# Overlapping the last attention tile with the start of the FFN phase: SBUF layouts aligned across phases and the full phase barrier replaced by per-buffer events

A Trainium2 kernel in raw Bass for eight cores, reviewed for correctness before it was run.

## The reference

~~~python
import numpy as np
import jax
import jax.numpy as jnp
def _softmax(x, axis=-1):
    return jax.nn.softmax(x, axis=axis)
def _gelu(x):
    return jax.nn.gelu(x, approximate=True)
def _silu(x):
    return jax.nn.silu(x)
def _sigmoid(x):
    return jax.nn.sigmoid(x)
def _layernorm(x, axis=-1, eps=1e-5):
    m = jnp.mean(x, axis=axis, keepdims=True)
    v = jnp.var(x, axis=axis, keepdims=True)
    return (x - m) / jnp.sqrt(v + eps)
def _scatter_add(tgt, idx, src, axis=0):
    return tgt.at[idx].add(src)
def _segment_sum(src, seg, n):
    return jax.ops.segment_sum(src, seg, n)
kernel_name = 'mk_sandwich_d1_jaxref_1024_57324f'
def setup_inputs(seed: int = 0):
    np.random.seed(seed)
    _w = jnp.asarray
    def _L0_attn_setup():
        import jax, jax.numpy as jnp
        import numpy as np
        EMBED_DIM = 1024
        EXPAND_RATIO = 128
        B, N = (4, 2048)
        def _rmsnorm(x, w, eps=1e-06):
            return x * jax.lax.rsqrt(jnp.mean(x * x, axis=-1, keepdims=True) + eps) * w
        def _gla_scan(q, k, v, g):
            b, n, h, d = q.shape
            qs, ks_, vs, gs = (jnp.moveaxis(t, 1, 0) for t in (q, k, v, g))
            S0 = jnp.zeros((b, h, d, d), dtype=q.dtype)
            def step(S, inp):
                q_t, k_t, v_t, g_t = inp
                S = jnp.exp(g_t)[..., :, None] * S + k_t[..., :, None] * v_t[..., None, :]
                o_t = jnp.einsum('bhk,bhkv->bhv', q_t, S)
                return (S, o_t)
            _, outs = jax.lax.scan(step, S0, (qs, ks_, vs, gs))
            return jnp.moveaxis(outs, 0, 1)
        key = jax.random.key(seed)
        ks = jax.random.split(key, 6)
        std = 0.02
        d = EMBED_DIM
        return {'x': jax.random.normal(ks[0], (B, N, d), dtype=jnp.float32), 'Wq': jax.random.normal(ks[1], (d, d), dtype=jnp.float32) * std, 'Wk': jax.random.normal(ks[2], (d, d), dtype=jnp.float32) * std, 'Wv': jax.random.normal(ks[3], (d, d), dtype=jnp.float32) * std, 'Wo': jax.random.normal(ks[4], (d, d), dtype=jnp.float32) * std, 'norm_w': jnp.ones((d,), dtype=jnp.float32)}
    _L0_attn_in = _L0_attn_setup()
    def _L0_ffn_setup():
        import jax, jax.numpy as jnp
        import numpy as np
        DIM = 1024
        def _reference_tuple_inner(x, W_r, W_k, W_v, mu_r, mu_k):
            B, T, C = x.shape
            x_prev = jnp.concatenate([jnp.zeros((B, 1, C), x.dtype), x[:, :-1, :]], axis=1)
            xr = mu_r * x + (1.0 - mu_r) * x_prev
            xk = mu_k * x + (1.0 - mu_k) * x_prev
            r = jax.nn.sigmoid(jnp.einsum('btc,dc->btd', xr, W_r))
            k = jnp.einsum('btc,dc->btd', xk, W_k)
            k_act = jnp.square(jax.nn.relu(k))
            out = r * jnp.einsum('btc,dc->btd', k_act, W_v)
            new_state = x[:, -1, :]
            return (out, new_state)
        key = jax.random.key(seed)
        ks = jax.random.split(key, 6)
        B, T, C = (8, 2048, DIM)
        x = jax.random.normal(ks[0], (B, T, C), dtype=jnp.float32)
        s = 1.0 / np.sqrt(C)
        W_r = jax.random.uniform(ks[1], (C, C), jnp.float32, -s, s)
        W_k = jax.random.uniform(ks[2], (C, C), jnp.float32, -s, s)
        W_v = jax.random.uniform(ks[3], (C, C), jnp.float32, -s, s)
        mu_r = jax.random.uniform(ks[4], (C,), jnp.float32)
        mu_k = jax.random.uniform(ks[5], (C,), jnp.float32)
        return {'x': x, 'W_r': W_r, 'W_k': W_k, 'W_v': W_v, 'mu_r': mu_r, 'mu_k': mu_k}
    _L0_ffn_in = _L0_ffn_setup()
    _d = {
        "L0_attn_x": _L0_attn_in["x"],
        "L0_attn_Wq": _L0_attn_in["Wq"],
        "L0_attn_Wk": _L0_attn_in["Wk"],
        "L0_attn_Wv": _L0_attn_in["Wv"],
        "L0_attn_Wo": _L0_attn_in["Wo"],
        "L0_attn_norm_w": _L0_attn_in["norm_w"],
        "L0_ffn_W_r": _L0_ffn_in["W_r"],
        "L0_ffn_W_k": _L0_ffn_in["W_k"],
        "L0_ffn_W_v": _L0_ffn_in["W_v"],
        "L0_ffn_mu_r": _L0_ffn_in["mu_r"],
        "L0_ffn_mu_k": _L0_ffn_in["mu_k"],
    }
    _x0 = _d["L0_attn_x"]
    _d["L0_attn_x"] = jax.random.normal(jax.random.fold_in(jax.random.key(seed), 1), (2, 16384, 1024), dtype=_x0.dtype)
    del _x0
    return _d
def reference(L0_attn_x, L0_attn_Wq, L0_attn_Wk, L0_attn_Wv, L0_attn_Wo, L0_attn_norm_w, L0_ffn_W_r, L0_ffn_W_k, L0_ffn_W_v, L0_ffn_mu_r, L0_ffn_mu_k):
    def _L0_attn_ref(x, Wq, Wk, Wv, Wo, norm_w):
        import jax, jax.numpy as jnp
        import numpy as np
        EMBED_DIM = 1024
        EXPAND_RATIO = 128
        B, N = (4, 2048)
        def _rmsnorm(x, w, eps=1e-06):
            return x * jax.lax.rsqrt(jnp.mean(x * x, axis=-1, keepdims=True) + eps) * w
        def _gla_scan(q, k, v, g):
            b, n, h, d = q.shape
            qs, ks_, vs, gs = (jnp.moveaxis(t, 1, 0) for t in (q, k, v, g))
            S0 = jnp.zeros((b, h, d, d), dtype=q.dtype)
            def step(S, inp):
                q_t, k_t, v_t, g_t = inp
                S = jnp.exp(g_t)[..., :, None] * S + k_t[..., :, None] * v_t[..., None, :]
                o_t = jnp.einsum('bhk,bhkv->bhv', q_t, S)
                return (S, o_t)
            _, outs = jax.lax.scan(step, S0, (qs, ks_, vs, gs))
            return jnp.moveaxis(outs, 0, 1)
        b, n, D = x.shape
        hd = EXPAND_RATIO
        h = D // hd
        q = jax.nn.silu(x @ Wq.T)
        f = jax.nn.sigmoid(x @ Wk.T)
        log_f = jax.nn.log_sigmoid(f)
        k = 1.0 - f
        v = x @ Wv.T
        def split_heads(t):
            return t.reshape(b, n, h, hd)
        out = _gla_scan(split_heads(q), split_heads(k), split_heads(v), split_heads(log_f))
        out = out.reshape(b, n, D)
        out = _rmsnorm(out, norm_w)
        return out @ Wo.T
    def _L0_ffn_ref(x, W_r, W_k, W_v, mu_r, mu_k):
        import jax, jax.numpy as jnp
        import numpy as np
        DIM = 1024
        def _reference_tuple_inner(x, W_r, W_k, W_v, mu_r, mu_k):
            B, T, C = x.shape
            x_prev = jnp.concatenate([jnp.zeros((B, 1, C), x.dtype), x[:, :-1, :]], axis=1)
            xr = mu_r * x + (1.0 - mu_r) * x_prev
            xk = mu_k * x + (1.0 - mu_k) * x_prev
            r = jax.nn.sigmoid(jnp.einsum('btc,dc->btd', xr, W_r))
            k = jnp.einsum('btc,dc->btd', xk, W_k)
            k_act = jnp.square(jax.nn.relu(k))
            out = r * jnp.einsum('btc,dc->btd', k_act, W_v)
            new_state = x[:, -1, :]
            return (out, new_state)
        return _reference_tuple_inner(x, W_r, W_k, W_v, mu_r, mu_k)[0]
    x = L0_attn_x
    x = x + _layernorm(_L0_attn_ref(_layernorm(x, axis=-1), L0_attn_Wq, L0_attn_Wk, L0_attn_Wv, L0_attn_Wo, L0_attn_norm_w), axis=-1)
    x = x + _layernorm(_L0_ffn_ref(_layernorm(x, axis=-1), L0_ffn_W_r, L0_ffn_W_k, L0_ffn_W_v, L0_ffn_mu_r, L0_ffn_mu_k), axis=-1)
    return x
~~~

## The kernel before

This version passed the check below.

Parts that the change does not touch are left out, as marked.

~~~python
import numpy as np
import concourse.bass as bass
import concourse.mybir as mybir
from concourse.bass_utils import run_bass_kernel_spmd
from contextlib import ExitStack
F32 = mybir.dt.float32
BF16 = mybir.dt.bfloat16
AF = mybir.ActivationFunctionType
ALU = mybir.AluOpType
D = 1024
NCH = 8
H = 8
HD = 128
CH = 128
TILE = 256
MSH = 44.0
EPS_LN = 1e-5
EPS_RMS = 1e-6
INV_D = 1.0 / D
E_MSH = float(np.exp(-MSH))
class Bld:
    ENGS = ("sync", "vector", "scalar", "gpsimd", "tensor")
    def __init__(self, nc, ctx, sem_names):
# ... lines 24 to 27 left out
        for name in sem_names:
            self.sem[name] = ctx.enter_context(nc.semaphore(name))
            self.cnt[name] = 0
        self.q = {e: [] for e in self.ENGS}
    def op(self, eng, fn, wait=(), inc=(), nop=False):
        wmax = {}
        for s, v in wait:
            if v > 0:
                wmax[s] = max(v, wmax.get(s, 0))
# ... lines 37 to 39 left out
        for s, k in inc:
            self.cnt[s] += k
            incs.append((self.sem[s], k))
            ev = (s, self.cnt[s])
        def closure(e, fn=fn, waits=waits, incs=tuple(incs), nop=nop):
            for sem, v in waits:
                e.wait_ge(sem, v)
# ... lines 47 to 52 left out
        return ev
    def wait(self, eng, *evs):
        wmax = {}
        for s, v in evs:
# ... lines 57 to 62 left out
        self.q[eng].append(closure)
    def flush(self):
        for e in self.ENGS:
            ops = self.q[e]
# ... lines 67 to 72 left out
            getattr(self.block, e)(body)
    def ev(self, s):
        return (s, self.cnt[s])
def build_program(tok, warm):
# ... lines 77 to 80 left out
    xN = nc.dram_tensor("xN", [tok, D], F32, kind="ExternalInput").ap()
    w_in = {nm: nc.dram_tensor(nm, [D, D], F32, kind="ExternalInput").ap()
            for nm in ("wqT", "wkT", "wvT", "woT", "wrT", "wk2T", "wv2T")}
    nwv = nc.dram_tensor("nwv", [128, NCH], F32, kind="ExternalInput").ap()
    murv = nc.dram_tensor("murv", [128, NCH], F32, kind="ExternalInput").ap()
    mukv = nc.dram_tensor("mukv", [128, NCH], F32, kind="ExternalInput").ap()
    identv = nc.dram_tensor("identv", [128, 128], F32, kind="ExternalInput").ap()
    mask4v = nc.dram_tensor("mask4v", [128, 512], BF16, kind="ExternalInput").ap()
    outN = nc.dram_tensor("outN", [tok - warm, D], F32, kind="ExternalOutput").ap()
    oh_scr = nc.dram_tensor("oh_scr", [nt * 128, NCH * TILE], BF16).ap()
    ol_scr = nc.dram_tensor("ol_scr", [nt * 128, NCH * TILE], BF16).ap()
    xNc = xN.rearrange("(n p) d -> p n d", p=128)
    outNc = outN.rearrange("(n p) d -> p n d", p=128)
    def o_dram(scr, p):
        return scr[p * 128:(p + 1) * 128, :].rearrange("p (c n) -> p c n", n=TILE)
    ctx = ExitStack()
# ... lines 97 to 99 left out
    def sb(stack, name, shape, dt):
        return stack.enter_context(nc.sbuf_tensor(name, shape, dt))
# ... lines 102 to 120 left out
    ring = [ctx.enter_context(nc.psum_tensor(f"ps{i}", [128, 512], F32)) for i in range(8)]
    def vop(fn, *waits, nop=False):
        return op("vector", fn, wait=[("V", C["V"])] + list(waits), inc=[("V", 1)], nop=nop)
    def sop(fn, *waits):
        return op("scalar", fn, wait=[("S", C["S"])] + list(waits), inc=[("S", 1)])
    def gop(fn, *waits):
        return op("gpsimd", fn, wait=[("G", C["G"])] + list(waits), inc=[("G", 1)])
    def dma(out, in_, sem, *waits):
        return op("sync", lambda e: e.dma_start(out=out, in_=in_), wait=waits, inc=[(sem, 16)])
    for t, val in ((onescb, 1.0), (b_p44, MSH), (b_m44, -MSH), (mhalf, -0.5)):
        vop(lambda e, t=t, val=val: e.memset(t[:], val), nop=True)
# ... lines 132 to 140 left out
    n_stage = [0]
    def stager(src_ap, dst_h, dst_l, home, done, scale_nw=False):
        srcc = src_ap.rearrange("(c p) n -> p c n", p=128)
        def load(ci):
# ... lines 145 to 161 left out
        for ci in range(NCH):
            i, evl = load(ci)
            yield
            split(ci, i, evl)
    def run(gens, n):
        for _ in range(n):
            while gens:
# ... lines 169 to 173 left out
    def tok_job(xh, xl, j, wh, wl, half, *waits):
# ... lines 175 to 178 left out
        for ci in range(NCH):
            for n, (xo, wo) in enumerate(((xh, wh), (xh, wl), (xl, wh))):
                first, last = ci == 0 and n == 0, ci == NCH - 1 and n == 2
                op("tensor", lambda e, xo=xo, wo=wo, ci=ci, first=first, last=last: e.matmul(
                    bank[:], xo[:, ci, js], wo[:, ci, hs], start=first, stop=last),
                   wait=wv if first else (), inc=[("T", 1)] if last else ())
        return i, bank, ev("T")
    def feat_job(wh, wl, xh, xl, i2, ts, *waits):
        i, bank = take()
        wv = list(waits) + ring_free[i]
        for k in range(2):
            ds = slice((2 * i2 + k) * 128, (2 * i2 + k + 1) * 128)
            os = slice(k * TILE + ts.start, k * TILE + ts.stop)
            for ci in range(NCH):
                for n, (wo, xo) in enumerate(((wh, xh), (wh, xl), (wl, xh))):
                    first = k == 0 and ci == 0 and n == 0
                    last = k == 1 and ci == NCH - 1 and n == 2
                    op("tensor", lambda e, xo=xo, wo=wo, ci=ci, os=os, ds=ds, first=first,
                       last=last: e.matmul(bank[:, os], wo[:, ci, ds], xo[:, ci, ts],
                                           start=first, stop=last),
                       wait=wv if first else (), inc=[("T", 1)] if last else ())
        return i, bank[:].rearrange("p (k n) -> p k n", n=TILE)[:, :, ts], ev("T")
    def abreast(jobs, evs):
        got = [take() for _ in jobs]
        for ci in range(NCH):
            for (parts, waits), (i, bank) in zip(jobs, got):
                for k, (cs, (sh, sl), (mh, ml)) in enumerate(parts):
                    for n, (so, mo) in enumerate(((sh, mh), (sh, ml), (sl, mh))):
# ... lines 207 to 211 left out
                        op("tensor", lambda e, cs=cs, so=so, mo=mo, ci=ci, bank=bank,
                           first=first, last=last: e.matmul(bank[:, cs], so(ci), mo(ci),
                                                            start=first, stop=last),
                           wait=wv, inc=[("T", 1)] if last else ())
                if ci == NCH - 1:
                    yield i, bank, ev("T")
    ab_free = [[] for _ in range(6)]
    v1_free = [[] for _ in range(6)]
    rs_free = [[] for _ in range(6)]
    def norm_cols(k, halves, waits, col=None):
        for h, src in enumerate(halves):
            vop(lambda e, src=src, h=h: e.bn_stats(st6[:, k, 6 * h:6 * h + 6], src), *waits[h])
        vop(lambda e: e.bn_aggr(mv[:, k, :], st6[:, k, :]))
        if col is None:
            ev1 = vop(lambda e: e.tensor_scalar_add(v1[:, k:k + 1], mv[:, k, 1:2], EPS_LN),
                      *v1_free[k])
            evp = gop(lambda e: e.tensor_tensor(aa[:, k:k + 1], v1[:, k:k + 1], mhalf[:],
                                                ALU.pow), ev1, ev_set, *ab_free[k])
            v1_free[k] = [evp]
        else:
            ev1 = vop(lambda e: e.tensor_scalar(v1[:, k:k + 1], mv[:, k, 1:2],
                                                rr2c[:, col:col + 1], EPS_LN,
                                                ALU.mult, ALU.add), *v1_free[k])
            evp = gop(lambda e: e.tensor_tensor(rs[:, k:k + 1], v1[:, k:k + 1], mhalf[:],
                                                ALU.pow), ev1, *rs_free[k])
            v1_free[k] = [evp]
            evp = vop(lambda e: e.tensor_tensor(aa[:, k:k + 1], rs[:, k:k + 1],
                                                rrc[:, col:col + 1], ALU.mult),
                      evp, *ab_free[k])
            rs_free[k] = [evp]
        return vop(lambda e: e.tensor_scalar(bb[:, k:k + 1], mv[:, k, 0:1], aa[:, k:k + 1], -1.0,
                                             ALU.mult, ALU.mult), evp, *ab_free[k])
    ctxA = ExitStack()
    wA = {}
    for nm in ("wk", "wq", "wv"):
        wA[nm + "h"] = sb(ctxA, nm + "h", [128, NCH, D], BF16)
        wA[nm + "l"] = sb(ctxA, nm + "l", [128, NCH, D], BF16)
    xt = sb(ctxA, "xt", [128, 2, D], F32)
    lnh = [sb(ctxA, f"lnh{i}", [128, NCH, TILE], BF16) for i in range(2)]
    lnl = [sb(ctxA, f"lnl{i}", [128, NCH, TILE], BF16) for i in range(2)]
    kf = sb(ctxA, "kf", [128, H, TILE], F32)
    qs = sb(ctxA, "qs", [128, H, TILE], F32)
    gb = sb(ctxA, "gb", [128, H, TILE], F32)
    ebq = sb(ctxA, "ebq", [128, H, CH], F32)
    ebk = sb(ctxA, "ebk", [128, H, CH], F32)
    pl = sb(ctxA, "pl", [128, H], F32)
    qt_h = sb(ctxA, "qt_h", [128, 2, H, CH], BF16)
    qt_l = sb(ctxA, "qt_l", [128, 2, H, CH], BF16)
    kt_h = sb(ctxA, "kt_h", [128, 2, H, CH], BF16)
    kt_l = sb(ctxA, "kt_l", [128, 2, H, CH], BF16)
    vt_h = sb(ctxA, "vt_h", [128, 3, H, HD], BF16)
    vt_l = sb(ctxA, "vt_l", [128, 3, H, HD], BF16)
    with ExitStack() as early:
        sb(early, "kx_h0", [128, H, CH], BF16)
        slots.append(sb(early, "wst2", [128, D], F32)[:])
        sb(early, "kx_l0", [128, H, CH], BF16)
        slots.append(sb(early, "wst3", [128, D], F32)[:])
        with ExitStack() as first:
            xt0 = sb(first, "xt0", [128, 1, D], F32)
        kf0 = sb(early, "kf0", [128, H, CH], F32)
        qs0 = sb(early, "qs0", [128, H, CH], F32)
        gb0 = sb(early, "gb0", [128, H, CH], F32)
        lnh0 = sb(early, "lnh_0", [128, NCH, CH], BF16)
        lnl0 = sb(early, "lnl_0", [128, NCH, CH], BF16)
    kx_h = sb(ctxA, "kx_h", [128, 3, H, CH], BF16)
    kx_l = sb(ctxA, "kx_l", [128, 3, H, CH], BF16)
    A_h = sb(ctxA, "A_h", [128, 2, 512], BF16)
    A_l = sb(ctxA, "A_l", [128, 2, 512], BF16)
    Ax_h = sb(ctxA, "Ax_h", [128, 2, 512], BF16)
    Ax_l = sb(ctxA, "Ax_l", [128, 2, 512], BF16)
    os_h = sb(ctxA, "os_h", [128, H, TILE], BF16)
    os_l = sb(ctxA, "os_l", [128, H, TILE], BF16)
# ... lines 284 to 288 left out
    def half_of(p):
        return (1,) if p == 0 else (0, 1)
    def span_of(p):
        return slice(128, 256) if p == 0 else slice(0, TILE)
    def own(p, j=None):
        if p == 0:
            return kf0, qs0, gb0, slice(0, CH)
        return kf, qs, gb, slice(0, TILE) if j is None else slice(j * CH, (j + 1) * CH)
    def ln_of(p, j=None):
        if p == 0:
            return lnh0, lnl0, slice(0, CH)
        js = slice(0, TILE) if j is None else slice(j * CH, (j + 1) * CH)
        return lnh[p % 2], lnl[p % 2], js
    def x_of(p, j):
        return xt0[:, 0, :] if p == 0 else xt[:, j, :]
    def load_x(p):
        if p == 0:
            at["x_ld"] = dma(xt0[:], xNc[:, 0:1, :], "LX0")
        else:
            at["x_ld"] = dma(xt[:], xNc[:, 2 * p - 1:2 * p + 1, :], "LX", *at["xt"])
    ln_ab = {}
    def ln_stats(p):
        for j in half_of(p):
            xj = x_of(p, j)
            k = j if p else 4
            ln_ab[p, j] = norm_cols(k, [xj[:, 0:512], xj[:, 512:1024]], [[at["x_ld"]]] * 2)
    def ln_apply(p):
        for j in half_of(p):
            xj = x_of(p, j)
# ... lines 318 to 322 left out
            ln_ab[p, j] = evn
    def turn_x(p):
        for j in half_of(p):
            xj = x_of(p, j)
            dh, dl, js = ln_of(p, j)
            free = at["lnT"][p % 2] if p else []
            for g in range(2):
                i, bank = take()
                for b in range(4):
                    c = 4 * g + b
                    op("tensor", lambda e, b=b, c=c, xj=xj, bank=bank: e.transpose(
                        bank[:, b * 128:(b + 1) * 128], xj[:, c * 128:(c + 1) * 128],
                        ident[:]),
                       wait=[ln_ab[p, j], ev_c] + ring_free[i] if b == 0 else (),
                       inc=[("T", 1)] if b == 3 else ())
                evt = ev("T")
# ... lines 339 to 361 left out
    def put_v(p, j, half, i, bank, evt):
# ... lines 363 to 371 left out
        if p:
            at["lnT"][p % 2] = [evt]
    def k_tile(p):
        xh, xl, ts = ln_of(p)
        for i2 in range(4):
            got = feat_job(wA["wkh"], wA["wkl"], xh, xl, i2, ts, ck[p]["lnT"])
            put_k(p, *got, slice(2 * i2, 2 * i2 + 2))
    def gate(p):
        kp, _, gp, fs = own(p)
        evg = sop(lambda e: e.activation(out=gp[:, :, fs], in_=kp[:, :, fs], func=AF.Sigmoid),
# ... lines 382 to 385 left out
        ck[p]["g"] = sop(lambda e: e.activation(out=gp[:, :, fs], in_=gp[:, :, fs], func=AF.Ln))
    def q_job(p, i2):
        xh, xl, ts = ln_of(p)
        got = feat_job(wA["wqh"], wA["wql"], xh, xl, i2, ts)
        put_q(p, *got, slice(2 * i2, 2 * i2 + 2))
    def v_job(p, j, half):
        pp = p % 2
        put_v(p, j, half, *tok_job(lnh[pp], lnl[pp], j, wA["wvh"], wA["wvl"], half))
    def scan(p, j):
        _, _, gp, js = own(p, j)
        for h in range(H):
            evb = op("vector", lambda e, h=h: e.tensor_tensor_scan(
                gp[:, h, js], gp[:, h, js], gp[:, h, js], 0.0, ALU.add, ALU.bypass),
                wait=[("V", C["V"]), ck[p]["g"]] if h == 0 else (), inc=[("V", 1)], nop=True)
        ck[p][f"b{j}"] = evb
    def prep(p, j):
# ... lines 402 to 407 left out
        ev_ek = sop(lambda e: e.activation(out=ebk[:], in_=gp[:, :, js], func=AF.Exp,
                                           bias=b_m44[:, 0:1], scale=-1.0), *at["ebk"])
        ev_pl = sop(lambda e: e.activation(out=pl[:].unsqueeze(2),
                                           in_=gp[:, :, js.stop - 1:js.stop],
                                           func=AF.Exp, bias=b_p44[:, 0:1]), *at["pl"])
        ev_q = vop(lambda e: e.tensor_tensor(ebq[:], qp[:, :, js], ebq[:], ALU.mult),
                   c["q"], ev_eq)
        ev_k = gop(lambda e: e.tensor_tensor(ebk[:], kp[:, :, js], ebk[:], ALU.mult),
                   c["k"], ev_ek)
        ev_qh = sop(lambda e: e.activation(out=qt_h[:, sl], in_=ebq[:], func=AF.Copy),
                    ev_q, *at["qt"][sl])
        c[f"qt{j}"] = vop(lambda e: e.tensor_tensor(qt_l[:, sl], ebq[:], qt_h[:, sl],
                                                    ALU.subtract), ev_qh)
        ev_kh = sop(lambda e: e.activation(out=kt_h[:, sl], in_=ebk[:], func=AF.Copy),
                    ev_k, *at["kt"][sl])
        c[f"kt{j}"] = gop(lambda e: e.tensor_tensor(kt_l[:, sl], ebk[:], kt_h[:, sl],
                                                    ALU.subtract), ev_kh)
        plb = pl[:].unsqueeze(2).broadcast_to([128, H, CH])
        ev_x = gop(lambda e: e.tensor_tensor(ebk[:], ebk[:], plb, ALU.mult), ev_pl)
        ev_xh = sop(lambda e: e.activation(out=kx_h[:, sx], in_=ebk[:], func=AF.Copy),
                    ev_x, *at["kx"][sx])
        c[f"kx{j}"] = gop(lambda e: e.tensor_tensor(kx_l[:, sx], ebk[:], kx_h[:, sx],
                                                    ALU.subtract), ev_xh)
        at["ebq"], at["ebk"], at["pl"] = [c[f"qt{j}"]], [c[f"kx{j}"]], [ev_x]
        if p == 0:
            at["A"] = at["Ax"] = at["os"] = at["osq"] = [ev_k, ev_q, ev_pl]
        elif j == 1:
            at["kf"], at["qs"], at["gb"] = [ev_k], [ev_q], [ev_pl]
    def before(p, j):
        return (p, 0) if j == 1 else (p - 1, 1)
    def gla_scores(p, j):
        n = 2 * p - 1 + j
        sl, sx = n % 2, (n - 1) % 3
        c = ck[p]
        got = []
        for g4 in range(2):
            i, bank = take()
            for m in range(12):
                h, t = 4 * g4 + m // 3, m % 3
                ko, qo = ((kt_h, qt_h), (kt_h, qt_l), (kt_l, qt_h))[t]
                cs = slice((m // 3) * 128, (m // 3 + 1) * 128)
                op("tensor", lambda e, ko=ko, qo=qo, h=h, cs=cs, m=m, bank=bank: e.matmul(
                    bank[:, cs], ko[:, sl, h, :], qo[:, sl, h, :], start=m == 0, stop=m == 11),
                   wait=[c[f"kt{j}"], c[f"qt{j}"]] + ring_free[i] if m == 0 else (),
                   inc=[("T", 1)] if m == 11 else ())
            evt = ev("T")
            evm = vop(lambda e, bank=bank: e.tensor_tensor(bank[:], bank[:], mask4[:], ALU.mult),
                      evt, ev_c)
            evh = sop(lambda e, g4=g4, bank=bank: e.activation(
# ... lines 457 to 464 left out
        if n > 0:
            bp, bj = before(p, j)
            ev_kx = ck[bp][f"kx{bj}"]
            for g4 in range(2):
                i, bank = take()
                for m in range(12):
# ... lines 471 to 473 left out
                    op("tensor", lambda e, ko=ko, qo=qo, h=h, cs=cs, m=m, bank=bank: e.matmul(
                        bank[:, cs], ko[:, sx, h, :], qo[:, sl, h, :], start=m == 0,
                        stop=m == 11),
                       wait=[ev_kx] + ring_free[i] if m == 0 else (),
                       inc=[("T", 1)] if m == 11 else ())
                evt = ev("T")
# ... lines 480 to 487 left out
        at["qt"][sl] = [evt]
    def gla_out(p, j):
        n = 2 * p - 1 + j
        js = slice(j * 128, (j + 1) * 128)
        c = ck[p]
        s0, s1 = n % 3, (n - 1) % 3
        for g4 in range(2):
# ... lines 495 to 500 left out
            for k, (sv, pairs, waits) in enumerate(parts):
                for m in range(12):
                    h = 4 * g4 + m // 3
                    vo, ao = pairs[m % 3]
                    cs = slice((m // 3) * 128, (m // 3 + 1) * 128)
                    first, last = k == 0 and m == 0, k == len(parts) - 1 and m == 11
                    op("tensor", lambda e, vo=vo, ao=ao, sv=sv, h=h, cs=cs, g4=g4, first=first,
                       last=last, bank=bank: e.matmul(
                           bank[:, cs], vo[:, sv, h, :], ao[:, g4, cs], start=first, stop=last),
                       wait=waits + (ring_free[i] if first else []) if m == 0 else (),
                       inc=[("T", 1)] if last else ())
            evt = ev("T")
            b3 = bank[:].rearrange("p (h n) -> p h n", n=128)
            h4 = slice(4 * g4, 4 * g4 + 4)
            evh = sop(lambda e, b3=b3, h4=h4: e.activation(
                out=os_h[:, h4, js], in_=b3, func=AF.Copy), evt, *at["os"])
            evq = sop(lambda e, g4=g4, bank=bank: e.activation(
                out=osq[:, g4 * 512:(g4 + 1) * 512], in_=bank[:], func=AF.Square), *at["osq"])
            evl = vop(lambda e, b3=b3, h4=h4: e.tensor_tensor(
                os_l[:, h4, js], b3, os_h[:, h4, js], ALU.subtract), evq)
            ring_free[i] = [evl]
        at["A"] = at["Ax"] = [evt]
        at["vt"][s1] = [evt]
        c[f"o{j}"] = evl
        c[f"sq{j}"] = evq
    def gla_rms(p, j):
        n = 2 * p - 1 + j
        i, bank = take()
        for h in range(H):
            op("tensor", lambda e, h=h: e.matmul(
                bank[:, 0:1], osq[:, h * 128:(h + 1) * 128], onescb[:], start=h == 0,
                stop=h == H - 1),
               wait=[ck[p][f"sq{j}"], ev_set] + ring_free[i] if h == 0 else (),
               inc=[("T", 1)] if h == H - 1 else ())
        evt = ev("T")
        at["osq"] = [evt]
        ev1 = vop(lambda e: e.tensor_scalar(rv[:, j:j + 1], bank[:, 0:1], INV_D, EPS_RMS,
                                            ALU.mult, ALU.add), evt, *at["rv"][j])
        ring_free[i] = [ev1]
        evp = gop(lambda e: e.tensor_tensor(rrc[:, n:n + 1], rv[:, j:j + 1], mhalf[:], ALU.pow),
                  ev1, ev_set)
        at["rv"][j] = [evp]
    def store_o(p):
        ts = span_of(p)
        evo = ck[p]["o1"]
        dma(o_dram(oh_scr, p)[:, :, ts], os_h[:, :, ts], "SO", evo)
        at["os"] = [dma(o_dram(ol_scr, p)[:, :, ts], os_l[:, :, ts], "SO", evo)]
    split_ev = {nm: {} for nm in ("wk", "wq", "wv")}
    order = [(nm, ci) for nm in ("wk", "wq", "wv") for ci in range(NCH)]
    landed = {}
    def fetch():
        if not order:
            return
        nm, ci = order.pop(0)
        i = n_stage[0] % len(slots)
        n_stage[0] += 1
        srcc = w_in[nm + "T"].rearrange("(c p) n -> p c n", p=128)
        landed[nm, ci] = i, dma(slots[i], srcc[:, ci, :], f"LS{i}", *slot_ev[i])
    def split(nm, *cis):
        for ci in cis:
            i, evl = landed[nm, ci]
            wh, wl = wA[nm + "h"], wA[nm + "l"]
            sl = slots[i]
            evh = sop(lambda e, ci=ci, sl=sl: e.activation(out=wh[:, ci, :], in_=sl,
                                                           func=AF.Copy), evl)
            split_ev[nm][ci] = vop(lambda e, ci=ci, sl=sl: e.tensor_tensor(
                wl[:, ci, :], sl, wh[:, ci, :], ALU.subtract), evh)
            slot_ev[i] = [split_ev[nm][ci]]
            fetch()
    def feat_parts(p, blocks, wh, wl):
        xh, xl, ts = ln_of(p)
        w = ts.stop - ts.start
        return [(slice(n * w, (n + 1) * w),
                 tuple(lambda ci, t=t, b=b: t[:, ci, b * 128:(b + 1) * 128] for t in (wh, wl)),
# ... lines 575 to 615 left out
    for (p, bl), (i, bank, evt) in zip(wide, abreast(
            [feat_parts(p, bl, wA["wqh"], wA["wql"]) for p, bl in wide],
            lambda ci: split_ev["wq"][ci])):
        put_q(p, i, in_bank(bank, p), evt, slice(bl[0], bl[-1] + 1))
    split("wv", 6, 7)
    at["kx"][1] = at["kx"][2] = [ev for evs in slot_ev[2:] for ev in evs]
    del slots[2:]
    scan(0, 1)
    turn_x(2)
    load_x(3)
    scan(1, 0)
    prep(0, 1)
    prep(1, 0)
    scan(1, 1)
    wv_jobs = [(p, j, half) for p, j in ((0, 1), (1, 0), (1, 1)) for half in range(2)]
    for (p, j, half), (i, bank, evt) in zip(wv_jobs, abreast(
            [tok_parts(*job, wA["wvh"], wA["wvl"]) for job in wv_jobs],
            lambda ci: split_ev["wv"][ci])):
        put_v(p, j, half, i, bank, evt)
    gla_scores(0, 1)
    prep(1, 1)
    bld.flush()
    ev_w = {}
    ctxB = ExitStack()
    last = {}
    for p in range(2, nt):
        k_tile(p)
        if p == nt - 1:
            last["k"] = ev("T")
        if p + 1 < nt:
            ln_stats(p + 1)
        if p == 2:
            gla_out(0, 1)
        gate(p)
        gla_scores(p - 1, 0)
        if p == 2:
            gla_rms(0, 1)
            store_o(0)
        q_job(p, 0)
        q_job(p, 1)
        if p + 1 < nt:
            ln_apply(p + 1)
        scan(p, 0)
        gla_out(p - 1, 0)
        gla_scores(p - 1, 1)
        q_job(p, 2)
        q_job(p, 3)
        if p == nt - 1:
            last["q"] = ev("T")
        scan(p, 1)
        gla_rms(p - 1, 0)
        gla_out(p - 1, 1)
        if p + 1 < nt:
            turn_x(p + 1)
            if p + 2 < nt:
                load_x(p + 2)
        v_job(p, 0, 0)
        gla_rms(p - 1, 1)
        store_o(p - 1)
        prep(p, 0)
        v_job(p, 0, 1)
        v_job(p, 1, 0)
        prep(p, 1)
        v_job(p, 1, 1)
        if p == nt - 1:
            last["v"] = ev("T")
        bld.flush()
    for j in range(2):
        gla_scores(nt - 1, j)
        gla_out(nt - 1, j)
        gla_rms(nt - 1, j)
    store_o(nt - 1)
    ev_A_end = [(s, C[s]) for s in ("V", "S", "G", "T", "SO", "LX")]
    bld.flush()
    ctxA.close()
    def sbB(name, shape, dt):
        return sb(ctxB, name, shape, dt)
    wB = {}
    for nm in ("wo", "wk2", "wr", "wv2"):
        wB[nm + "h"] = sbB(nm + "h", [128, NCH, D], BF16)
        wB[nm + "l"] = sbB(nm + "l", [128, NCH, D], BF16)
    o_h = sbB("o_h", [128, NCH, TILE], BF16)
    o_l = sbB("o_l", [128, NCH, TILE], BF16)
    x2 = [sbB(f"x2_{i}", [128, 2, D], F32) for i in range(2)]
    lnd = sbB("lnd", [128, 2, D], F32)
    dmix = lnd[:].rearrange("p a (c n) -> p (a c) n", n=TILE)
    ln2T = sbB("ln2T", [128, NCH, TILE + 1], F32)
    xm = sbB("xm", [128, 2, D], F32)
    xr_h = sbB("xr_h", [128, NCH, TILE], BF16)
    xr_l = sbB("xr_l", [128, NCH, TILE], BF16)
    xk_h = sbB("xk_h", [128, NCH, TILE], BF16)
    xk_l = sbB("xk_l", [128, NCH, TILE], BF16)
    kc_h = sbB("kc_h", [128, NCH, TILE], BF16)
    kc_l = sbB("kc_l", [128, NCH, TILE], BF16)
    rf = sbB("rf", [128, 2, D], F32)
    bt = {"o_mm": ev_A_end[:], "mixed": ev_A_end[:], "xk_mm": ev_A_end[:],
          "xr_mm": ev_A_end[:], "kc_mm": ev_A_end[:], "rf": [ev_A_end[:], ev_A_end[:]],
          "xm": [ev_A_end[:], ev_A_end[:]], "ln2": [None, None], "T_ev": [], "T_mm": [],
          "x2_ld": [None, None], "x2_free": [ev_A_end[:], ev_A_end[:]]}
    def load_o(q):
        ts = span_of(q)
        dma(o_h[:, :, ts], o_dram(oh_scr, q)[:, :, ts], "LO", *bt["o_mm"])
        bt["o_ld"] = dma(o_l[:, :, ts], o_dram(ol_scr, q)[:, :, ts], "LO")
    def load_x2(q):
        b, js, n0 = q % 2, half_of(q), 0 if q == 0 else 2 * q - 1
        bt["x2_ld"][b] = dma(x2[b][:, js[0]:2, :], xNc[:, n0:n0 + len(js), :], f"LX{b}",
                             *bt["x2_free"][b])
    def wo_chunk(q, j):
        xb = x2[q % 2]
        got = [tok_job(o_h, o_l, j, wB["woh"], wB["wol"], h, ev_w["wo"][0], bt["o_ld"])
               for h in range(2)]
        bt["o_mm"] = [got[1][2]]
        evb = norm_cols(j, [g[1][:] for g in got], [[g[2]] for g in got], col=2 * q - 1 + j)
        evx = sop(lambda e: e.activation(out=xb[:, j, :], in_=xb[:, j, :], func=AF.Identity,
                                         bias=bb[:, j:j + 1]), evb, bt["x2_ld"][q % 2])
        for h, (i, bank, _) in enumerate(got):
            hs = slice(h * 512, (h + 1) * 512)
            evv = vop(lambda e, hs=hs, bank=bank: e.scalar_tensor_tensor(
                xb[:, j, hs], bank[:], aa[:, j:j + 1], xb[:, j, hs], ALU.mult, ALU.add), evx)
            ring_free[i] = [evv]
        ab_free[j] = [evv]
        k = 2 + j
        evb = norm_cols(k, [xb[:, j, 0:512], xb[:, j, 512:1024]], [[], []])
        evn = sop(lambda e: e.activation(out=lnd[:, j, :], in_=xb[:, j, :], func=AF.Identity,
                                         scale=aa[:, k:k + 1], bias=bb[:, k:k + 1]),
                  evb, *bt["mixed"])
        ab_free[k] = [evn]
        bt["ln2"][j] = evn
    def carry():
        bt["carry"] = vop(lambda e: e.tensor_copy(ln2T[:, :, 0:1], ln2T[:, :, TILE:TILE + 1]),
                          *bt["T_ev"])
    def turn_chunk(j):
        for g in range(2):
            i, bank = take()
            for b in range(4):
                c = 4 * g + b
                op("tensor", lambda e, b=b, c=c, bank=bank: e.transpose(
                    bank[:, b * 128:(b + 1) * 128], lnd[:, j, c * 128:(c + 1) * 128], ident[:]),
                   wait=[bt["ln2"][j]] + ring_free[i] if b == 0 else (),
                   inc=[("T", 1)] if b == 3 else ())
            evt = ev("T")
# ... lines 757 to 761 left out
            ring_free[i] = [evs]
            bt["T_ev"] = [evs]
    def diff():
        vop(lambda e: e.tensor_tensor(dmix, ln2T[:, :, 1:TILE + 1], ln2T[:, :, 0:TILE],
                                      ALU.subtract), *bt["T_ev"], *bt["T_mm"])
    def mix(mu, dst_h, dst_l, free):
        for g in range(2):
            m4 = xm[:, g, :].rearrange("p (c n) -> p c n", n=TILE)
            for b in range(4):
                c = 4 * g + b
                evm = vop(lambda e, b=b, c=c, m4=m4: e.scalar_tensor_tensor(
                    m4[:, b, :], dmix[:, c, :], mu[:, c:c + 1], ln2T[:, c, 0:TILE],
                    ALU.mult, ALU.add), *bt["xm"][g], ev_c)
            evh = sop(lambda e, g=g, m4=m4: e.activation(
                out=dst_h[:, 4 * g:4 * g + 4, :], in_=m4, func=AF.Copy), evm, *free)
            evl = vop(lambda e, g=g, m4=m4: e.tensor_tensor(
                dst_l[:, 4 * g:4 * g + 4, :], m4, dst_h[:, 4 * g:4 * g + 4, :], ALU.subtract),
                evh)
            bt["xm"][g] = [evl]
        bt["mixed"] = [evl]
        return evl
    def wk2_tile(q):
        ts = slice(0, TILE)
        for i2 in range(4):
            i, bank, evt = feat_job(wB["wk2h"], wB["wk2l"], xk_h, xk_l, i2, ts, ev_w["wk2"][0],
                                    bt["xk"])
            kr = xm[:, i2 % 2, 0:512].rearrange("p (c n) -> p c n", n=TILE)
            evr = sop(lambda e, kr=kr, bank=bank: e.activation(out=kr, in_=bank, func=AF.Relu),
                      evt, *bt["xm"][i2 % 2])
            ring_free[i] = [evr]
            evq = vop(lambda e, kr=kr: e.tensor_tensor(kr, kr, kr, ALU.mult), evr)
            cs = slice(2 * i2, 2 * i2 + 2)
            evh = sop(lambda e, cs=cs, kr=kr: e.activation(out=kc_h[:, cs, :], in_=kr,
                                                           func=AF.Copy), evq, *bt["kc_mm"])
            bt["xm"][i2 % 2] = [vop(lambda e, cs=cs, kr=kr: e.tensor_tensor(
                kc_l[:, cs, :], kr, kc_h[:, cs, :], ALU.subtract), evh)]
        bt["kc"] = ev("V")
        bt["xk_mm"] = [evt]
    def wr_tile(q):
        for j in range(2):
            for h in range(2):
                i, bank, evt = tok_job(xr_h, xr_l, j, wB["wrh"], wB["wrl"], h, ev_w["wr"][0],
                                       bt["xr"])
                evs = sop(lambda e, j=j, h=h, bank=bank: e.activation(
                    out=rf[:, j, h * 512:(h + 1) * 512], in_=bank[:], func=AF.Sigmoid),
                    evt, *bt["rf"][j])
                ring_free[i] = [evs]
        bt["xr_mm"] = [evt]
        bt["r"] = evs
    def wv2_chunk(q, j):
        b = q % 2
        xb = x2[b]
        got = [tok_job(kc_h, kc_l, j, wB["wv2h"], wB["wv2l"], h, ev_w["wv2"][0], bt["kc"])
               for h in range(2)]
        bt["kc_mm"] = [got[1][2]]
        for h, (i, bank, evt) in enumerate(got):
            hs = slice(h * 512, (h + 1) * 512)
            ring_free[i] = [vop(lambda e, hs=hs, bank=bank: e.tensor_tensor(
                rf[:, j, hs], bank[:], rf[:, j, hs], ALU.mult), evt, bt["r"])]
        k = 4 + j
        evb = norm_cols(k, [rf[:, j, 0:512], rf[:, j, 512:1024]], [[], []])
        evx = sop(lambda e: e.activation(out=xb[:, j, :], in_=xb[:, j, :], func=AF.Identity,
                                         bias=bb[:, k:k + 1]), evb)
        evv = vop(lambda e: e.scalar_tensor_tensor(
            xb[:, j, :], rf[:, j, :], aa[:, k:k + 1], xb[:, j, :], ALU.mult, ALU.add), evx)
        ab_free[k] = [evv]
        bt["rf"][j] = [evv]
        bt["x2_free"][b] = [dma(outNc[:, 2 * q - 2 + j, :], xb[:, j, :], f"SB{b}", evv)]
    for nm in ("wo", "wk2", "wr", "wv2"):
        ev_w[nm] = [None]
    homes = {"wo": [last["k"]], "wk2": [last["q"]], "wr": [last["v"]], "wv2": ev_A_end}
    gens = [stager(w_in[nm + "T"], wB[nm + "h"], wB[nm + "l"], homes[nm], ev_w[nm],
                   scale_nw=nm == "wo") for nm in ("wo", "wk2", "wr", "wv2")]
    load_o(0)
    load_x2(0)
    op("vector", lambda e: e.memset(ln2T[:], 0.0), wait=ev_A_end, inc=[("V", 1)], nop=True)
    vop(lambda e: e.tensor_tensor(rr2c[:], rrc[:], rrc[:], ALU.mult))
    run(gens, 9)
    wo_chunk(0, 1)
    load_o(1)
    load_x2(1)
    run(gens, 4)
    wo_chunk(1, 0)
    carry()
    turn_chunk(1)
    bt["mixed"] = bt["T_mm"]
    bt["x2_free"][0] = [bt["ln2"][1]]
    run(gens, 4)
    wo_chunk(1, 1)
    load_o(2)
    load_x2(2)
    carry()
    turn_chunk(0)
    turn_chunk(1)
    diff()
    bt["xk"] = mix(muk, xk_h, xk_l, bt["xk_mm"])
    bt["xr"] = mix(mur, xr_h, xr_l, bt["xr_mm"])
    run(gens, 8)
    bld.flush()
    for q in range(1, nt):
        more = q + 1 < nt
        wk2_tile(q)
        if q == 1:
            run(gens, 9)
        if more:
            wo_chunk(q + 1, 0)
            wo_chunk(q + 1, 1)
            if q + 2 < nt:
                load_o(q + 2)
        wr_tile(q)
        if more:
            carry()
            turn_chunk(0)
            turn_chunk(1)
            diff()
            bt["xk"] = mix(muk, xk_h, xk_l, bt["xk_mm"])
        wv2_chunk(q, 0)
        if more:
            bt["xr"] = mix(mur, xr_h, xr_l, bt["xr_mm"])
        wv2_chunk(q, 1)
        if q + 2 < nt:
            load_x2(q + 2)
        bld.flush()
    bld.wait("sync", ev("SB0"), ev("SB1"), ev("SO"))
    bld.flush()
    ctxB.close()
    ctx.close()
    return nc
_WARM = 128
_SLICE = 4096
def _consts():
    import ml_dtypes
    tri = np.triu(np.ones((128, 128), dtype=np.float32))
    mask4 = np.tile(tri, (1, 4)).astype(ml_dtypes.bfloat16)
# ... lines 896 to 914 left out
def kernel(L0_attn_x, L0_attn_Wq, L0_attn_Wk, L0_attn_Wv, L0_attn_Wo, L0_attn_norm_w,
           L0_ffn_W_r, L0_ffn_W_k, L0_ffn_W_v, L0_ffn_mu_r, L0_ffn_mu_k):
    x = np.asarray(L0_attn_x, dtype=np.float32)
    B, N, _ = x.shape
# ... lines 919 to 941 left out
~~~

## The change

The old program drained the whole attention phase with `ev_A_end` before any phase-B buffer could be touched. This version reorders both SBUF layouts so that each phase-B tensor lies on attention tensors that die together, and gives it only the event of their last reader. The last attention tile `L` is then emitted interleaved with weight staging, the first `wo_chunk` calls, the transposes and the mixing. `rr2c` is computed per column in `gla_rms`, and each reload of the scratch tensors waits on its own store through `o_ev`.

~~~diff
--- before.py
+++ after.py
@@ -246,15 +246,18 @@
     for nm in ("wk", "wq", "wv"):
         wA[nm + "h"] = sb(ctxA, nm + "h", [128, NCH, D], BF16)
         wA[nm + "l"] = sb(ctxA, nm + "l", [128, NCH, D], BF16)
     xt = sb(ctxA, "xt", [128, 2, D], F32)
-    lnh = [sb(ctxA, f"lnh{i}", [128, NCH, TILE], BF16) for i in range(2)]
-    lnl = [sb(ctxA, f"lnl{i}", [128, NCH, TILE], BF16) for i in range(2)]
+    odd, even = (nt - 2) % 2, (nt - 1) % 2
+    lnh, lnl = [None, None], [None, None]
+    for i in (odd, even):
+        lnh[i] = sb(ctxA, f"lnh{i}", [128, NCH, TILE], BF16)
+        lnl[i] = sb(ctxA, f"lnl{i}", [128, NCH, TILE], BF16)
     kf = sb(ctxA, "kf", [128, H, TILE], F32)
     qs = sb(ctxA, "qs", [128, H, TILE], F32)
-    gb = sb(ctxA, "gb", [128, H, TILE], F32)
     ebq = sb(ctxA, "ebq", [128, H, CH], F32)
     ebk = sb(ctxA, "ebk", [128, H, CH], F32)
+    gb = sb(ctxA, "gb", [128, H, TILE], F32)
     pl = sb(ctxA, "pl", [128, H], F32)
     qt_h = sb(ctxA, "qt_h", [128, 2, H, CH], BF16)
     qt_l = sb(ctxA, "qt_l", [128, 2, H, CH], BF16)
     kt_h = sb(ctxA, "kt_h", [128, 2, H, CH], BF16)
@@ -428,8 +431,9 @@
                     ev_x, *at["kx"][sx])
         c[f"kx{j}"] = gop(lambda e: e.tensor_tensor(kx_l[:, sx], ebk[:], kx_h[:, sx],
                                                     ALU.subtract), ev_xh)
         at["ebq"], at["ebk"], at["pl"] = [c[f"qt{j}"]], [c[f"kx{j}"]], [ev_x]
+        c["used"] = dict(kf=ev_k, qs=ev_q, gb=ev_pl)
         if p == 0:
             at["A"] = at["Ax"] = at["os"] = at["osq"] = [ev_k, ev_q, ev_pl]
         elif j == 1:
             at["kf"], at["qs"], at["gb"] = [ev_k], [ev_q], [ev_pl]
@@ -522,8 +526,9 @@
         at["A"] = at["Ax"] = [evt]
         at["vt"][s1] = [evt]
         c[f"o{j}"] = evl
         c[f"sq{j}"] = evq
+    rr_ev = {}
     def gla_rms(p, j):
         n = 2 * p - 1 + j
         i, bank = take()
         for h in range(H):
@@ -539,13 +544,19 @@
         ring_free[i] = [ev1]
         evp = gop(lambda e: e.tensor_tensor(rrc[:, n:n + 1], rv[:, j:j + 1], mhalf[:], ALU.pow),
                   ev1, ev_set)
         at["rv"][j] = [evp]
+        rr_ev[n] = gop(lambda e: e.tensor_tensor(rr2c[:, n:n + 1], rrc[:, n:n + 1],
+                                                 rrc[:, n:n + 1], ALU.mult))
+        c = ck[p]
+        c["rms"] = evt
+    o_ev = {}
     def store_o(p):
         ts = span_of(p)
         evo = ck[p]["o1"]
         dma(o_dram(oh_scr, p)[:, :, ts], os_h[:, :, ts], "SO", evo)
         at["os"] = [dma(o_dram(ol_scr, p)[:, :, ts], os_l[:, :, ts], "SO", evo)]
+        o_ev[p] = at["os"][0]
     split_ev = {nm: {} for nm in ("wk", "wq", "wv")}
     order = [(nm, ci) for nm in ("wk", "wq", "wv") for ci in range(NCH)]
     landed = {}
     def fetch():
@@ -635,16 +646,11 @@
     gla_scores(0, 1)
     prep(1, 1)
     bld.flush()
     ev_w = {}
-    ctxB = ExitStack()
-    last = {}
-    for p in range(2, nt):
+    for p in range(2, nt - 1):
         k_tile(p)
-        if p == nt - 1:
-            last["k"] = ev("T")
-        if p + 1 < nt:
-            ln_stats(p + 1)
+        ln_stats(p + 1)
         if p == 2:
             gla_out(0, 1)
         gate(p)
         gla_scores(p - 1, 0)
@@ -652,70 +658,62 @@
             gla_rms(0, 1)
             store_o(0)
         q_job(p, 0)
         q_job(p, 1)
-        if p + 1 < nt:
-            ln_apply(p + 1)
+        ln_apply(p + 1)
         scan(p, 0)
         gla_out(p - 1, 0)
         gla_scores(p - 1, 1)
         q_job(p, 2)
         q_job(p, 3)
-        if p == nt - 1:
-            last["q"] = ev("T")
         scan(p, 1)
         gla_rms(p - 1, 0)
         gla_out(p - 1, 1)
-        if p + 1 < nt:
-            turn_x(p + 1)
-            if p + 2 < nt:
-                load_x(p + 2)
+        turn_x(p + 1)
+        if p + 2 < nt:
+            load_x(p + 2)
         v_job(p, 0, 0)
         gla_rms(p - 1, 1)
         store_o(p - 1)
         prep(p, 0)
         v_job(p, 0, 1)
         v_job(p, 1, 0)
         prep(p, 1)
         v_job(p, 1, 1)
-        if p == nt - 1:
-            last["v"] = ev("T")
         bld.flush()
-    for j in range(2):
-        gla_scores(nt - 1, j)
-        gla_out(nt - 1, j)
-        gla_rms(nt - 1, j)
-    store_o(nt - 1)
-    ev_A_end = [(s, C[s]) for s in ("V", "S", "G", "T", "SO", "LX")]
-    bld.flush()
     ctxA.close()
+    ctxB = ExitStack()
     def sbB(name, shape, dt):
         return sb(ctxB, name, shape, dt)
     wB = {}
-    for nm in ("wo", "wk2", "wr", "wv2"):
+    def home_of(nm):
         wB[nm + "h"] = sbB(nm + "h", [128, NCH, D], BF16)
         wB[nm + "l"] = sbB(nm + "l", [128, NCH, D], BF16)
+    home_of("wo")
+    home_of("wk2")
+    home_of("wr")
     o_h = sbB("o_h", [128, NCH, TILE], BF16)
     o_l = sbB("o_l", [128, NCH, TILE], BF16)
-    x2 = [sbB(f"x2_{i}", [128, 2, D], F32) for i in range(2)]
+    x2_0 = sbB("x2_0", [128, 2, D], F32)
+    xk_h = sbB("xk_h", [128, NCH, TILE], BF16)
+    xk_l = sbB("xk_l", [128, NCH, TILE], BF16)
     lnd = sbB("lnd", [128, 2, D], F32)
-    dmix = lnd[:].rearrange("p a (c n) -> p (a c) n", n=TILE)
+    x2_1 = sbB("x2_1", [128, 2, D], F32)
+    xm = sbB("xm", [128, 2, D], F32)
     ln2T = sbB("ln2T", [128, NCH, TILE + 1], F32)
-    xm = sbB("xm", [128, 2, D], F32)
     xr_h = sbB("xr_h", [128, NCH, TILE], BF16)
     xr_l = sbB("xr_l", [128, NCH, TILE], BF16)
-    xk_h = sbB("xk_h", [128, NCH, TILE], BF16)
-    xk_l = sbB("xk_l", [128, NCH, TILE], BF16)
     kc_h = sbB("kc_h", [128, NCH, TILE], BF16)
     kc_l = sbB("kc_l", [128, NCH, TILE], BF16)
     rf = sbB("rf", [128, 2, D], F32)
-    bt = {"o_mm": ev_A_end[:], "mixed": ev_A_end[:], "xk_mm": ev_A_end[:],
-          "xr_mm": ev_A_end[:], "kc_mm": ev_A_end[:], "rf": [ev_A_end[:], ev_A_end[:]],
-          "xm": [ev_A_end[:], ev_A_end[:]], "ln2": [None, None], "T_ev": [], "T_mm": [],
-          "x2_ld": [None, None], "x2_free": [ev_A_end[:], ev_A_end[:]]}
-    def load_o(q):
-        ts = span_of(q)
-        dma(o_h[:, :, ts], o_dram(oh_scr, q)[:, :, ts], "LO", *bt["o_mm"])
+    home_of("wv2")
+    x2 = [x2_0, x2_1]
+    dmix = lnd[:].rearrange("p a (c n) -> p (a c) n", n=TILE)
+    bt = {"ln2": [None, None], "T_ev": [], "T_mm": [], "x2_ld": [None, None],
+          "x2_free": [None, None], "rf": [None, None], "xm": [None, None]}
+    def load_o(q, ts=None):
+        ts = ts or span_of(q)
+        dma(o_h[:, :, ts], o_dram(oh_scr, q)[:, :, ts], "LO", o_ev[q], *bt["o_mm"])
         bt["o_ld"] = dma(o_l[:, :, ts], o_dram(ol_scr, q)[:, :, ts], "LO")
     def load_x2(q):
         b, js, n0 = q % 2, half_of(q), 0 if q == 0 else 2 * q - 1
         bt["x2_ld"][b] = dma(x2[b][:, js[0]:2, :], xNc[:, n0:n0 + len(js), :], f"LX{b}",
@@ -724,9 +722,10 @@
         xb = x2[q % 2]
         got = [tok_job(o_h, o_l, j, wB["woh"], wB["wol"], h, ev_w["wo"][0], bt["o_ld"])
                for h in range(2)]
         bt["o_mm"] = [got[1][2]]
-        evb = norm_cols(j, [g[1][:] for g in got], [[g[2]] for g in got], col=2 * q - 1 + j)
+        evb = norm_cols(j, [g[1][:] for g in got], [[g[2], rr_ev[2 * q - 1 + j]] for g in got],
+                        col=2 * q - 1 + j)
         evx = sop(lambda e: e.activation(out=xb[:, j, :], in_=xb[:, j, :], func=AF.Identity,
                                          bias=bb[:, j:j + 1]), evb, bt["x2_ld"][q % 2])
         for h, (i, bank, _) in enumerate(got):
             hs = slice(h * 512, (h + 1) * 512)
@@ -782,8 +781,10 @@
         return evl
     def wk2_tile(q):
         ts = slice(0, TILE)
         for i2 in range(4):
+            if q == 1:
+                run(gens, 2)
             i, bank, evt = feat_job(wB["wk2h"], wB["wk2l"], xk_h, xk_l, i2, ts, ev_w["wk2"][0],
                                     bt["xk"])
             kr = xm[:, i2 % 2, 0:512].rearrange("p (c n) -> p c n", n=TILE)
             evr = sop(lambda e, kr=kr, bank=bank: e.activation(out=kr, in_=bank, func=AF.Relu),
@@ -826,47 +827,101 @@
             xb[:, j, :], rf[:, j, :], aa[:, k:k + 1], xb[:, j, :], ALU.mult, ALU.add), evx)
         ab_free[k] = [evv]
         bt["rf"][j] = [evv]
         bt["x2_free"][b] = [dma(outNc[:, 2 * q - 2 + j, :], xb[:, j, :], f"SB{b}", evv)]
+    L = nt - 1
     for nm in ("wo", "wk2", "wr", "wv2"):
         ev_w[nm] = [None]
-    homes = {"wo": [last["k"]], "wk2": [last["q"]], "wr": [last["v"]], "wv2": ev_A_end}
-    gens = [stager(w_in[nm + "T"], wB[nm + "h"], wB[nm + "l"], homes[nm], ev_w[nm],
+    free = {nm: [] for nm in ev_w}
+    gens = [stager(w_in[nm + "T"], wB[nm + "h"], wB[nm + "l"], free[nm], ev_w[nm],
                    scale_nw=nm == "wo") for nm in ("wo", "wk2", "wr", "wv2")]
+    bt["o_mm"] = at["xt"]
+    bt["x2_free"][0] = at["lnT"][odd]
+    k_tile(L)
+    free["wo"].append(ev("T"))
     load_o(0)
+    load_o(1, slice(0, CH))
     load_x2(0)
-    op("vector", lambda e: e.memset(ln2T[:], 0.0), wait=ev_A_end, inc=[("V", 1)], nop=True)
-    vop(lambda e: e.tensor_tensor(rr2c[:], rrc[:], rrc[:], ALU.mult))
-    run(gens, 9)
+    run(gens, 2)
+    gate(L)
+    gla_scores(L - 1, 0)
+    run(gens, 1)
+    q_job(L, 0)
+    q_job(L, 1)
+    run(gens, 1)
+    scan(L, 0)
+    gla_out(L - 1, 0)
+    gla_scores(L - 1, 1)
+    run(gens, 1)
+    q_job(L, 2)
+    q_job(L, 3)
+    free["wk2"].append(ev("T"))
+    scan(L, 1)
+    gla_rms(L - 1, 0)
+    gla_out(L - 1, 1)
+    prep(L, 0)
+    run(gens, 1)
+    v_job(L, 0, 0)
+    gla_rms(L - 1, 1)
+    store_o(L - 1)
+    prep(L, 1)
+    c = ck[L]
+    bt["mixed"] = [c["used"]["kf"]]
+    bt["x2_free"][1] = [c["used"]["qs"]]
+    bt["xm"] = [[c["qt1"], c["kx1"]]] * 2
+    bt["T_ev"] = [c["used"]["gb"]] + at["pl"]
+    op("vector", lambda e: e.memset(ln2T[:], 0.0), wait=[("V", C["V"])] + bt["T_ev"],
+       inc=[("V", 1)], nop=True)
+    bt["carry"] = ev("V")
+    run(gens, 3)
+    v_job(L, 0, 1)
     wo_chunk(0, 1)
-    load_o(1)
+    bt["x2_free"][0] = [bt["ln2"][1]]
     load_x2(1)
-    run(gens, 4)
+    load_o(1, slice(CH, TILE))
+    run(gens, 2)
+    v_job(L, 1, 0)
     wo_chunk(1, 0)
-    carry()
+    run(gens, 1)
     turn_chunk(1)
     bt["mixed"] = bt["T_mm"]
-    bt["x2_free"][0] = [bt["ln2"][1]]
-    run(gens, 4)
+    run(gens, 1)
     wo_chunk(1, 1)
     load_o(2)
     load_x2(2)
+    gla_scores(L, 0)
+    run(gens, 2)
+    v_job(L, 1, 1)
+    free["wr"].append(ev("T"))
+    bt["xk_mm"] = [ev("T")]
+    gla_out(L, 0)
+    run(gens, 1)
+    gla_scores(L, 1)
+    bt["xr_mm"] = bt["kc_mm"] = [ev("T")]
+    run(gens, 1)
     carry()
     turn_chunk(0)
     turn_chunk(1)
     diff()
     bt["xk"] = mix(muk, xk_h, xk_l, bt["xk_mm"])
+    gla_rms(L, 0)
+    gla_out(L, 1)
+    gla_rms(L, 1)
+    store_o(L)
+    free["wv2"] += [ck[L]["rms"], o_ev[L]]
+    bt["rf"] = [[ck[L]["rms"]]] * 2
     bt["xr"] = mix(mur, xr_h, xr_l, bt["xr_mm"])
-    run(gens, 8)
     bld.flush()
     for q in range(1, nt):
         more = q + 1 < nt
         wk2_tile(q)
-        if q == 1:
-            run(gens, 9)
         if more:
             wo_chunk(q + 1, 0)
+            if q == 1:
+                run(gens, 4)
             wo_chunk(q + 1, 1)
+            if q == 1:
+                run(gens, 4)
             if q + 2 < nt:
                 load_o(q + 2)
         wr_tile(q)
         if more:
@@ -874,8 +929,10 @@
             turn_chunk(0)
             turn_chunk(1)
             diff()
             bt["xk"] = mix(muk, xk_h, xk_l, bt["xk_mm"])
+        if q == 1:
+            run(gens, 8)
         wv2_chunk(q, 0)
         if more:
             bt["xr"] = mix(mur, xr_h, xr_l, bt["xr_mm"])
         wv2_chunk(q, 1)
~~~

## The check

The check is the build for the chip, then a run in the instruction-level simulator with its race detector on. The run must end, and the outputs must be finite and agree with the reference within bounds. The ways it can end:

A. it passes
B. a data race: two accesses to the same memory (SBUF, PSUM or DRAM) that nothing orders, a PSUM bank conflict among them
C. a semaphore race: a wait that different increments can meet, or an increment or clear that is not ordered with a wait and can change what the wait sees
D. deadlock or hang: instructions wait on each other for ever, whether the build finds the cycle, the simulator stops, or the run times out
E. NaN or inf turns up in an output or on the way
F. wrong values: finite, but they differ from the reference by more than the check allows
G. a read of memory that was never written or still holds another tile's data, or an access out of bounds
H. the build refuses the kernel: no space, an operand or instruction that the hardware rules do not allow, or a check of the builder such as low-precision accumulation
I. the chip stops the program with an error

## The review, before the run

The main risk is that phase-B tensors now overwrite attention tensors that are still in use. The first step is to compare addresses, then the event that guards each overlap.

**Layout (KiB per partition from the common base, nt = 17, L = 16, odd = 1, even = 0).**
- A: wk 0-32, wq 32-64, wv 64-96, xt 96-104, lnh/lnl[1] 104-112, lnh/lnl[0] 112-120, kf 120-128, qs 128-136, ebq/ebk 136-144, gb 144-152, pl 32 B, qt to 160, kt to 168, vt to 180, kx to 192, A/Ax to 200, os to 208.
- B: wo, wk2 and wr 0-96, o 96-104, x2_0 104-112, xk 112-120, lnd 120-128, x2_1 128-136, xm 136-144.
- B, continued: ln2T is 8·257·4 = 8224 B, exactly gb plus pl. Then xr to 160, kc to 168, rf 168-176, wv2 176-208.
- Each phase holds the same tensors as before, so space is unchanged. Using handles after `ctxA.close()` is like `kf0` after `early` closes.

**Guards.**
- o over xt: `bt["o_mm"] = at["xt"]`, the same event `load_x` relied on.
- x2_0 over lnh/lnl[1]: `at["lnT"][odd]`, the last `v_job(15,…)`. Tile 16 uses index 0.
- xk over lnh/lnl[0]: T after `v_job(L, 1, 1)`.
- lnd over kf: `ev_k` of `prep(L,1)`, the last G reader.
- x2_1 over qs: `ev_q` of the same call.
- xm over ebq/ebk: `[c["qt1"], c["kx1"]]`; both come after the S copies.
- ln2T over gb and pl: the memset waits for `ev_pl` (S, last gb reader) and `ev_x` (G, pl reader).
- xr and kc over qt and kt: T after `gla_scores(L,1)`, which includes its inter-chunk half.
- rf over vt: T of `gla_rms(L,1)`, after `gla_out(L,1)`.
- wv2 over vt_l, kx, A and os: that T event plus `o_ev[L]`. The final kx write has no T reader. However, `mix(muk…)` makes V wait on `kx1` and S wait on V, before the wv2 splits on both queues.

**Staging counts.** One `run` step performs the previous split and the next load, so wo, wk2, wr and wv2 finish at steps 9, 17, 25 and 33.
- Before `wo_chunk(0, 1)`: 2+1+1+1+1+3 = 9.
- Before `wk2_tile(1)`: 9+2+1+1+2+1+1 = 17.
- Inside `wk2_tile(1)`: 8 more, 25.
- Then 4+4 gives 33 before `wr_tile`. The later `run(gens, 8)` has nothing left.
- wk2 splits start at step 10, wr at 18 and wv2 at 26. Each follows its `free[...]` update, and `+=` mutates the same list object.

**Attention order for L.**
- `prep(L,0)` moved earlier, to n = 31: qt/kt slot 1 and kx slot 1. Their last readers are in `gla_scores(L-1,0)`, already emitted.
- `prep(L,1)` (n = 32) needs `gla_scores(L-1,1)`, also emitted.
- vt slots 1 and 2 are released by the two `gla_out(L-1,·)` calls before their writers.
- osq still alternates `gla_out`, `gla_rms`.

**Semaphores.**
- LO: loads 0 and the first half of 1 reach 64, and `wo_chunk(0,1)` waits for all 64. The second half waits for that chunk's matmul, so no later increment can satisfy that wait. `wo_chunk(1,0)` waits for 96, which is conservative.
- SO: each pair of stores is issued after the previous pair completed, through `at["os"]`, and `o_ev[q]` is the count after both, so it is unambiguous.
- LX0, LX1 and LS keep one ordered chain each.

**Deadlock.** Every wait names an already emitted event and each queue follows emission order, so no cycle can form. Each PSUM bank is returned before it is taken again.

**Values.** The first `carry()` is dropped, but the memset already makes column 0 zero, and `bt["carry"] = ev("V")` orders the transposed copy. The second `carry()` still moves the warm chunk's last token. `rr2c[:, n]` is squared on G after its pow, and the first `bn_stats` waits for `rr_ev`. Columns run 0 to 32. `bt` keys no longer initialised are all set before first use.

**Least trust:** the wv2 overlap, where the unread final kx write is ordered only transitively. The left-out bodies of `turn_x` and `stager` come next.

Chances: A 86%, B 6%, C 1%, D 1%, E 1%, F 2%, G 1%, H 2%, I 0%.

Forecast: A.

## The result

The version passed the check. It also gave the right result on a Trainium2 chip.

## An earlier try

An earlier version of this change failed with a data race:

~~~text
RaceCondition: Single-core race (core 0)
WRITE(osq) without proper synchronization with prior op READ(osq) which is PE instruction #11913, but this WRITE is only synchronized with PE instructions through #11888.
Prior Instruction I-19970 :  PE Matmult out=[dt.float32@ps7_set:[[512, 128], [1, 1]]] in=[dt.bfloat16@onescb_set:[[1, 128], [1, 1]], dt.bfloat16@osq_set:[[1024, 128], [1, 128]]] start_tensor_calc=True stop_tensor_calc=False tile_size=(128, 128) tile_position=(0, 0) 
Current Instruction I-18741 : ACT Activation out=[dt.bfloat16@osq_set:[[1024, 128], [1, 512]]] in=[dt.float32@ps5_set:[[512, 128], [1, 512]], 0, 1, 0] func=ActivationFunctionType.Square  update:S[S]++1
~~~

From that version to this one:

~~~diff
--- before.py
+++ after.py
@@ -897,20 +897,20 @@
     run(gens, 1)
     gla_scores(L, 1)
     bt["xr_mm"] = bt["kc_mm"] = [ev("T")]
     run(gens, 1)
     carry()
     turn_chunk(0)
     turn_chunk(1)
     diff()
     bt["xk"] = mix(muk, xk_h, xk_l, bt["xk_mm"])
+    gla_rms(L, 0)
     gla_out(L, 1)
-    gla_rms(L, 0)
     gla_rms(L, 1)
     store_o(L)
     free["wv2"] += [ck[L]["rms"], o_ev[L]]
     bt["rf"] = [[ck[L]["rms"]]] * 2
     bt["xr"] = mix(mur, xr_h, xr_l, bt["xr_mm"])
     bld.flush()
     for q in range(1, nt):
         more = q + 1 < nt
         wk2_tile(q)
~~~

## Why

**What the earlier try decides.** The diff from that version swaps two lines, `gla_rms(L, 0)` and `gla_out(L, 1)`, and nothing else. One order raced and the other passes, so that order is what kept the earlier version from passing.

`osq` is a single buffer. `gla_out` fills it with `func=AF.Square), *at["osq"])`, `gla_rms` reads it on the PE, and after the first value set in `prep(0, 1)` only `gla_rms` renews the release in the lines printed, with `at["osq"] = [evt]`. In the failed order, `gla_out(L, 1)` was emitted while `at["osq"]` still held the event of `gla_rms(L - 1, 1)`. Its Square therefore did not wait for `gla_rms(L, 0)`, which came later in code. That function's own wait, `ck[p][f"sq{j}"]` with `j` = 0, was met by the Square of `gla_out(L, 0)`, so the PE could read chunk 0's squares before, during or after the overwrite.

The tool's numbers fit. The Square of `g4 = 0` is ordered after the last matmul of its group. The group for `g4 = 1` then has two parts of 12 matmuls, and 11888 + 24 + 1 = 11913, the first matmul of the next `gla_rms`. This assumes that PE numbers count matmuls only.

In the passing order `gla_rms(L, 0)` stands first and renews `at["osq"]`. The Square of `gla_out(L, 1)` waits on it, and `gla_rms(L, 1)` waits on `sq1`.

**Overlaid SBUF.** 4096 + 128 tokens are 33 chunks, so nt = 17, L = 16, odd = 1 and even = 0. `x2_0` covers `lnh[1]` and `lnl[1]`, last read by tile 15, and waits on `at["lnT"][odd]`. `xk` covers index 0, which tile 16 reads, and waits on T after `v_job(L, 1, 1)`. With the two indices swapped, the first x2 load would overwrite tile 16's input (not run).

`ln2T` takes 8·257·4 = 8224 B, exactly `gb` (8192 B) plus `pl` (32 B). Its memset waits for `ev_pl`, the last read of `gb`, and for `at["pl"]`, the last read of `pl`. Without the second wait, V could zero `pl` under the GpSimd multiply (not run).

`wv2` covers part of `vt_l`, then `kx`, `A`, `Ax` and `os`. Its guard is `free["wv2"] += [ck[L]["rms"], o_ev[L]]`. The last `kx` write is covered because `mix(muk, ...)` waits on `c["kx1"]` through `bt["xm"]`, ahead of the `wv2` splits in both the V and S queues, if `stager` splits on V and S as `split` does.

**Staging counts.** The runs before `wo_chunk(0, 1)` sum to 2+1+1+1+1+3 = 9, which ends `wo`. The total is 17 before `wk2_tile(1)`, 25 inside it, and 33 before `wr_tile`. The `wk2` splits start at step 10 and its release is appended after step 5. For `wr` these are steps 18 and 15. Nine is the least for `wo`: at eight, its last split would not have been emitted when `wo_chunk` reads `ev_w["wo"][0]` (not run).

**Scratch and statistics.** Each `load_o` waits on `o_ev[q]`. The second half of tile 1 overwrites the columns that `wo_chunk(0, 1)` reads, so its load waits for that chunk's matmuls through `bt["o_mm"]`. The LO count therefore cannot pass 64 early. `rr2c` moved to GpSimd, and `rr_ev` orders it before V's use.

**Not settled.** The other guards are argued from code and one clean run; none was removed in a run shown. The body of `take` is left out, and those of `stager` and `turn_chunk` in part, so how `home` and `bt["carry"]` are consumed there, and on which queues the stager's splits run, is not visible.

## On a chip

The version also gave the right result on a Trainium2 chip, so the pass carried over in that run. The simulator alone leaves open how DMA completions spread in time: the Trainium skill page "DMA: Bandwidth & Descriptors" says that only the full semaphore count means all data has landed, and the LO waits traced here ask for the full count of every load issued so far. How much timing margin the new overlaps have on a chip rests on nothing shown.

## The review in hindsight

The forecast of A was right. The step that decided it, given the earlier try, is one line of the review: "osq still alternates `gla_out`, `gla_rms`." That alternation is exactly what the failed try lacked, and two swapped lines would have turned the answer into B. The line is correct but states the fact without quoting the wait `*at["osq"]` or its renewal in `gla_rms`.

The address table, the staging totals 9, 17, 25 and 33, and the LO count of 64 all agree with the code as printed; the run itself shows only a pass.

One weak point is the ranking. Least trust went to the `wv2` overlap, whose order the review had already traced through `mix(muk…)`. The single-buffered `osq`, in a block of calls reordered by hand, was the more fragile place: its release is set by one function and consumed by another, so the order of two calls is the whole protection.

## What to carry to other kernels

When a change reorders calls that share events through a table such as `at`, list every single-buffered tensor and check that its reader's call, which renews the release, is emitted before the next writer's call. A writer emitted too early picks up an old event and waits on nothing useful, which the race detector reported here as a write "only synchronized" with an older PE instruction. When a full barrier is replaced by per-buffer events, compute the overlaid addresses and name the last reader and the last writer on each engine and DMA queue for every overlap.
